# A change to a kernel

A Trainium2 kernel in raw Bass. Each change is traced through the code before it is run; then its result is given, and at the end why.

## The inputs

From the reference program:

~~~python
kernel_name = 'mk_prb_d1_jaxref_r4_610d8c'
~~~

The reference program's inputs, by name, type and shape:

~~~text
L0_attn_x: float32 [1, 2048, 512]
L0_attn_Wq: float32 [512, 512]
L0_attn_Wkv: float32 [512, 256]
L0_attn_Wo: float32 [512, 512]
L0_attn_bo: float32 [512]
L0_ffn_gate_W_packed: int32 [4096, 256]
L0_ffn_gate_scales: float32 [4096, 16]
L0_ffn_up_W_packed: int32 [4096, 256]
L0_ffn_up_scales: float32 [4096, 16]
L0_ffn_down_W_packed: int32 [512, 2048]
L0_ffn_down_scales: float32 [512, 128]
~~~

## The kernel

This version passes the check below. Parts that the changes do not touch are left out, as marked.

~~~python
import math
from contextlib import ExitStack
import numpy as np
import concourse.bass as bass
from concourse import mybir
F32 = mybir.dt.float32
F32R = mybir.dt.float32r
F16 = mybir.dt.float16
BF16 = mybir.dt.bfloat16
I32 = mybir.dt.int32
ALU = mybir.AluOpType
ACT = mybir.ActivationFunctionType
AX = mybir.AxisListType
RMAX = bass.bass_isa.ReduceOp.max
P = 128
T, C = 2048, 512
HEADS, KVH, HD = 16, 4, 32
REP = HEADS // KVH
# ... lines 19 to 21 left out
KT = C // P
CH = 512
NCH = T // CH
TPC = CH // P
NT = T // P
GROUP = 2 * P
NG = MLP // GROUP
WORDS = GROUP * C // 2 // P
SB = WORDS * 2 // BLOCK
assert NG == HEADS
K_FIRST = 3 * 16 * NCH
AUG = 8
NB = 2
XS = 2.0 ** 4
WS = 2.0 ** 8
# ... lines 37 to 42 stand in the diff
GELU_A = 0.044715
SLOTS = 48
PV_LAG = 3
# ... lines 46 to 57 left out
BLOCKS = score_blocks()
# ... lines 59 to 66 left out
assert sum(MAX_PER_SLOT) == NMAX
# ... lines 68 to 70 left out
BLOCKS_BY_TURN = [sum(s <= turn for s in SCORE_SLOTS) for turn in TURN_MAX_AT]
# ... lines 72 to 77 left out
assert max(VALUES_AT) < SLOTS
# ... lines 79 to 82 left out
TURN_W_AT = {31: (0, 0), 32: (0, 1), 36: (1, 0), 37: (1, 1), 41: (2, 0), 42: (2, 1)}
ROW_SUMS_AT = 14
ADD_PARTS_AT, NORMALISE_AT, BIAS_AT = (19, 23), 36, 11
# ... lines 86 to 91 stand in the diff
TURN_FIRST_AT = {(3, 0): 0, (3, 2): 1}
def ffn_pieces():
    out = []
# ... lines 95 to 99 left out
PIECES = ffn_pieces()
assert len(PIECES) == SLOTS
def build(nc, x, Wq, Wkv, Wo, bo, packed, scales, augq, augk, out):
    x_d = x.rearrange("b t c -> (b t) c")
    out_d = out.rearrange("b t c -> (b t) c")
    q_s = nc.dram_tensor("q_parts", [2, HEADS * HD, T], F32, kind="Internal").ap()
    k_s = nc.dram_tensor("k_parts", [2, KVH * HD, T], F32, kind="Internal").ap()
    v_s = nc.dram_tensor("v_parts", [KVH, P, NT, 4 * HD], F16, kind="Internal").ap()
    aug_s = nc.dram_tensor("aug_rows", [HEADS * AUG, T], F32, kind="Internal").ap()
    l_s = nc.dram_tensor("l_parts", [2, LPARTS, T], F32, kind="Internal").ap()
    r_s = nc.dram_tensor("l_recips", [2, T], F32, kind="Internal").ap()
    o_s = nc.dram_tensor("o_heads", [2, HEADS, HD, T], F16, kind="Internal").ap()
    os_s = nc.dram_tensor("column_scales", [2, C], F32, kind="Internal").ap()
    w_s = nc.dram_tensor("wo_tops", [P], F32, kind="Internal").ap()
    with ExitStack() as ctx:
        def sb(name, shape, dt, c=ctx):
            return c.enter_context(nc.sbuf_tensor(name, shape, dt))
        def sem(name):
            return ctx.enter_context(nc.semaphore(name))
        xh = sb("xh", [P, KT, T], F16)
        xl = sb("xl", [P, KT, T], F16)
        acc = sb("acc", [P, NT, C], F32)
        ident = sb("ident", [P, P], F32)
# ... lines 123 to 146 left out
        os_out = sem("os_out")
        with ExitStack() as work:
# ... lines 149 to 153 left out
            wh = [tile(f"wh{b}", [P, 3, 2, C], F16) for b in range(2)]
            wl = [tile(f"wl{b}", [P, 3, 2, C], F16) for b in range(2)]
            cur = [tile(f"cur{b}", [P, 6], F32) for b in range(2)]
            qst = tile("qst", [P, NCH, CH], F32R)
            kst = [tile(f"kst{b}", [P, T], F32R) for b in range(2)]
            vst = tile("vst", [P, NT, 4 * HD], F16)
# ... lines 160 to 163 left out
            p_out = [sem(f"p_out{j}") for j in range(1 + KVH)]
            v_out = sem("v_out")
# ... lines 166 to 175 left out
def output_steps(nc, e, onh, onl, rb):
# ... lines 177 to 196 left out
    def spread_recips(sp, h):
# ... lines 198 to 200 left out
        sp.dma_start(rb[:], r_s[h % 2].rearrange("(c o t) -> c o t", o=1, t=CH).broadcast_to([NCH, HD, CH])
# ... lines 202 to 215 left out
    def output_hi(act, h):
# ... lines 217 to 219 left out
        nc.scalar.activation(onh[:], o3[h % 2][:, 0, :], ACT.Copy).then_inc(ohi_done, 1)
    def output_lo(pool, h):
# ... lines 222 to 224 left out
        nc.gpsimd.tensor_tensor(onl[:], o3[h % 2][:, 0, :], onh[:], ALU.subtract).then_inc(olo_done, 1)
    return load_sums, row_sums, store_recips, spread_recips, add_parts, normalise, output_hi, output_lo
def weight_steps(nc, e, banks):
    packed, ident, sc = e["packed"], e["ident"], e["sc"]
    raw, dec, wf, wh, wl, cur = (e[n] for n in ("raw", "dec", "wf", "wh", "wl", "cur"))
# ... lines 230 to 263 left out
    def turn_weights(pe, m, a, before, maxima):
# ... lines 265 to 269 left out
        for k in range(KT):
            at = a * C + k * P if m < 2 else k * GROUP + a * P
            mm = nc.tensor.transpose(banks[a][:, k * P:(k + 1) * P], wf[:, at:at + P], ident[:])
        mm.then_inc(wturn_done, 1)
    def weights_hi(act, m, a, before, b):
# ... lines 275 to 277 left out
        nc.scalar.activation(wh[b][:, m, a, :], banks[a][:], ACT.Copy,
                             scale=1.0 if m < 2 else cur[b][:, 4 + a:5 + a]).then_inc(wh_done, 1)
    def weights_lo(dve, m, a, before, b):
        dve.wait_ge(wh_done, before * 6 + 2 * m + a + 1)
# ... lines 282 to 287 stand in the diff
    xh, xl, acc, ident, mask_ts, mask_st, sc, tab, oscale, vscale, oback, os_s, os_done, os_out = (
        e[n] for n in ("xh", "xl", "acc", "ident", "mask_ts", "mask_st", "sc", "tab", "oscale", "vscale",
                       "oback", "os_s", "os_done", "os_out"))
    dec, wf, wh, wl, cur, qst, kst, vst, o3 = (
        e[n] for n in ("dec", "wf", "wh", "wl", "cur", "qst", "kst", "vst", "o3"))
    k_in, q_in, p_out, v_out, cur_done = (e[n] for n in ("k_in", "q_in", "p_out", "v_out", "cur_done"))
    with ExitStack() as ctx:
        def sb(name, shape, dt):
            return ctx.enter_context(nc.sbuf_tensor(name, shape, dt))
        def sem(name):
            return ctx.enter_context(nc.semaphore(name))
        xin = [acc[:, i * TPC:(i + 1) * TPC, :] for i in range(2)]
        wqn = acc[:, 2 * TPC:2 * TPC + KT, :]
        sraw = [acc[:, 2 * TPC + KT + m, :] for m in range(3)]
        augs = acc[:, 2 * TPC:2 * TPC + KT, :].rearrange("p k n -> p (k n)")
        augk_in = [t.rearrange("p (c n) -> p c n", n=CH) for t in (dec[:].rearrange("p a w -> p (a w)").bitcast(F32), wf[:])]
        wkv = xl[:, :, (NCH - 1) * CH:].bitcast(F32)
        xt = [[sb(f"xt{part}{i}", [P, KT, CH], F32R) for i in range(2)] for part in range(2)]
        wq = [sb(f"wq{part}", [P, KT, C], F32R) for part in range(2)]
        vst_too = sb("vst_too", [P, NT, 4 * HD], F16)
        wkvs = [t[:].rearrange("p t n -> p (t n)").bitcast(F32R).rearrange("p (k n) -> p k n", k=KT) for t in (vst, vst_too)]
# ... lines 309 to 315 stand in the diff
            at = small[:, used[0]:used[0] + size]
            used[0] += size
            return at.rearrange("p (a b) -> p a b", a=dims[0]) if len(dims) == 2 else at
        stats, mv = table(TPC, 6), table(TPC, 2)
        ve, sd, rs, nt_ = (table(TPC) for _ in range(4))
        big = [table(2 * NG if m < 2 else KT) for m in range(3)]
# ... lines 322 to 336 stand in the diff
        q_lo = sem("q_lo")
        sc_in = sem("sc_in")
# ... lines 339 to 349 left out
        xn_done = sem("xn_done")
        xn_rest = sem("xn_rest")
        turned = sem("turned")
        xthi_done = sem("xthi_done")
        xtlo_done = sem("xtlo_done")
        rs_done = sem("rs_done")
        xh_done = sem("xh_done")
        xl_done = sem("xl_done")
# ... lines 358 to 365 left out
        cleared = sem("cleared")
# ... lines 367 to 373 left out
        os_copied = sem("os_copied")
        NPROJ = 1 + KVH
# ... lines 376 to 378 left out
        load_raw, decode_step, turn_weights, weights_hi, weights_lo = weight_steps(nc, e, w_ps)
        QSCALE = float(np.float32(1 / np.sqrt(np.float32(HD))))
        def as_given(w):
            return w.rearrange("p (r g d) -> p g r d", r=REP, g=KVH)
        def by_heads(w):
            return w.rearrange("p (g r d) -> p g r d", r=REP, g=KVH)
        def wait_stored(eng, n):
            eng.wait_ge(p_out[n % NPROJ], 32 * (n // NPROJ + 1))
        with nc.Block() as block:
            @block.sync
            def _(sp):
                def load_x(c):
                    if c >= 2:
                        sp.wait_ge(turned, KT * (c - 1))
                    sp.dma_start(xin[c % 2], x_d[c * CH:(c + 1) * CH, :].rearrange("(j p) h -> p j h", p=P)
                                 ).then_inc(x_in[c % 2], 16)
                def first_head(c):
                    cols = slice(c * CH, (c + 1) * CH)
                    wait_stored(sp, NPROJ * c)
                    for part, at in ((0, HD), (0, 2 * HD), (1, 3 * HD)):
                        sp.dma_start(kst[0][at:at + HD, cols].bitcast(F32), k_s[part, 0:HD, cols]).then_inc(k_in[0], 16)
                    wait_stored(sp, NPROJ * c + 1)
                    sp.dma_start(qst[0:AUG, c, :].bitcast(F32), aug_s[0:AUG, cols]).then_inc(q_in[c], 16)
                    for part, at in ((0, HD), (1, 2 * HD), (0, 3 * HD)):
                        sp.dma_start(qst[at:at + HD, c, :].bitcast(F32), q_s[part, 0:HD, cols]).then_inc(q_in[c], 16)
                def store_v(c):
# ... lines 405 to 419 stand in the diff
                                 scales[m].rearrange("(t p) b -> p t b", p=P)).then_inc(sc_in, 16)
                sp.dma_start(sraw[2].rearrange("p (k b) -> p k b", k=KT),
# ... lines 422 to 426 left out
                for c in range(NCH):
                    cols = slice(c * CH, (c + 1) * CH)
                    if c + 2 < NCH:
                        load_x(c + 2)
                    for j in range(NPROJ):
                        n = NPROJ * c + j
                        dst = k_s if j == 0 else q_s
                        rows = slice(0, P) if j == 0 else slice((j - 1) * P, j * P)
                        sp.wait_ge(part_lo, n + 1)
                        sp.dma_start(dst[0, rows, cols], ph[n % 2].bitcast(F32)).then_inc(p_out[j], 16)
                        sp.dma_start(dst[1, rows, cols], pl[n % 2].bitcast(F32)).then_inc(p_out[j], 16)
                        if c and j == 1:
                            store_v(c - 1)
# ... lines 440 to 442 left out
                        if (c, j) == (1, 2):
                            sp.wait_ge(aug_out, 16)
                            sp.wait_ge(cleared, CLEARED)
                            first_head(0)
# ... lines 447 to 455 stand in the diff
                    pool.wait_ge(rs_done, c + 1)
                    for j in range(POOL_TILES, TPC):
                        last = nc.gpsimd.tensor_scalar(xin[c % 2][:, j, :], xin[c % 2][:, j, :], mv[:, j, 0:1],
                                                       rs[:, j:j + 1], ALU.subtract, ALU.mult)
                    last.then_inc(xn_rest, 1)
                nc.gpsimd.memset(ident[:], 0.0).then_inc(pool_step, 1)
# ... lines 462 to 464 left out
                nc.gpsimd.affine_select(out=ident[:], in_=ident[:], compare_op=ALU.not_equal, fill=1.0, base=0,
                                        pattern=[[-1, P]], channel_multiplier=1).then_inc(ident_done, 1)
                nc.gpsimd.affine_select(out=mask_ts[:], in_=mask_ts[:], compare_op=ALU.is_ge, fill=-1e30, base=0,
# ... lines 468 to 478 stand in the diff
                    pool.wait_ge(q_hi, k + 1)
                    nc.gpsimd.tensor_tensor(by_heads(wq[1][:, k, :]), as_given(wqn[:, k, :]),
# ... lines 481 to 486 stand in the diff
                    for c in range(NCH):
                        nc.gpsimd.tensor_scalar(kst[b][0:AUG, c * CH:(c + 1) * CH], augk_in[c // 2][0:AUG, c % 2], 1.0,
# ... lines 489 to 498 left out
            @block.tensor
            def _(pe):
# ... lines 501 to 511 stand in the diff
                    mm.then_inc(turned, 1)
                def project(c, j):
                    n = NPROJ * c + j
# ... lines 515 to 520 stand in the diff
                                                  start=(k == 0 and q == 0), stop=(k == KT - 1 and q == 2))
                    mm.then_inc(projected, 1)
                def project_v(c):
                    if c >= 1:
                        pe.wait_ge(v_lo, c)
                    for k in range(KT):
                        for q, (wpart, xpart) in enumerate(TERMS):
                            mm = nc.tensor.matmul(vps[:], wkvs[wpart][:, k, KVH * HD:], xt[xpart][c % 2][:, k, :],
                                                  start=(k == 0 and q == 0), stop=(k == KT - 1 and q == 2))
                    mm.then_inc(v_sum, 1)
                def turn_v(c):
                    pe.wait_ge(vsum_done, c + 1)
                    for j in range(TPC):
# ... lines 534 to 544 stand in the diff
                            pe.wait_ge(q_lo, KT)
# ... lines 546 to 553 stand in the diff
                    project_v(c)
                    if c == NCH - 1:
                        pe.wait_ge(os_done, 1)
                        pe.wait_ge(xl_done, KT * NCH)
                        nc.tensor.transpose(turn[0][0:2 * KT, 0:P], oboth, ident[:]).then_inc(os_turned, 1)
# ... lines 559 to 562 left out
            def _(act):
# ... lines 564 to 566 left out
                def turned_hi(c, k):
                    n = KT * c + k
                    if k == 0 and c >= 2:
                        act.wait_ge(v_sum, c - 1)
                    act.wait_ge(turned, n + 1)
                    nc.scalar.activation(xt[0][c % 2][:, k, :], turn[n % 2][:], ACT.Copy).then_inc(xthi_done, 1)
                    nc.scalar.activation(xh[:, k, c * CH:(c + 1) * CH], turn[n % 2][:], ACT.Copy, scale=XS
                                         ).then_inc(xh_done, 1)
                def values_hi(c):
                    act.wait_ge(v_turned, c + 1)
                    if c == 0:
                        act.wait_ge(vscale_done, 1)
                    if c >= 1:
                        act.wait_ge(v_out, 16 * KVH * c)
# ... lines 581 to 592 stand in the diff
                        n = NPROJ * c + j
                        act.wait_ge(projected, n + 1)
                        if n >= 2:
                            wait_stored(act, n - 2)
                        nc.scalar.activation(ph[n % 2], proj[n % 2][:], ACT.Copy, scale=QSCALE if j else 1.0
# ... lines 598 to 605 stand in the diff
                            for a in range(2):
                                weights_hi(act, TURN_FIRST_AT[c, j], a, 0, 0)
                    act.wait_ge(v_sum, c + 1)
                    if c >= 1:
                        act.wait_ge(v_turned, c)
                    nc.scalar.activation(vsum, vps[:], ACT.Copy).then_inc(vsum_done, 1)
                act.wait_ge(os_turned, 1)
                nc.scalar.activation(orows[0:2 * KT], turn[0][0:2 * KT, 0:P], ACT.Copy).then_inc(os_copied, 1)
# ... lines 614 to 617 left out
            def _(dve):
# ... lines 619 to 622 left out
                    dve.wait_ge(dve_step, steps[0])
                def layer_norm(c):
                    statistics(c)
# ... lines 626 to 637 stand in the diff
                        last = nc.vector.bn_aggr(mv[:, j, :], stats[:, j, :])
                    last.then_inc(stats_done, 1)
                def deviations(c):
                    xc = xin[c % 2]
# ... lines 642 to 650 left out
                    link(nc.vector.tensor_scalar(nt_, nt_, -0.5, 1.5, ALU.mult, ALU.add))
                    nc.vector.tensor_tensor(rs, rs, nt_, ALU.mult).then_inc(rs_done, 1)
                    dve.wait_ge(rs_done, c + 1)
# ... lines 654 to 660 stand in the diff
                    link(nc.vector.scalar_tensor_tensor(dst, idst, -1.0, dst, ALU.mult, ALU.max))
                    link(nc.vector.tensor_scalar(dst, dst, 1 / LIM, LIM, ALU.max, ALU.min))
                    link(nc.vector.tensor_scalar(dst.bitcast(I32), dst.bitcast(I32), 0x7F800000, None, ALU.bitwise_and))
                    link(nc.vector.tensor_scalar(idst.bitcast(I32), dst.bitcast(I32), -1.0, float(254 << 23),
                                                 ALU.mult, ALU.add))
                def row_scales(m):
                    dve.wait_ge(sc_in, 48)
                    if m < 2:
                        src = sraw[m].rearrange("p (t b) -> p t b", b=C // BLOCK)
                        powers(src, big[m], inv[m])
                        link(nc.vector.scalar_tensor_tensor(
                            sc[m][:].rearrange("p g (a b) -> p (g a) b", a=2), src, NIB * WS,
                            inv[m].unsqueeze(2).broadcast_to([P, 2 * NG, C // BLOCK]), ALU.mult, ALU.mult))
# ... lines 674 to 681 left out
                def scale_tables():
                    rows = big[0].rearrange("p (g a) -> p g a", a=2)
                    link(nc.vector.tensor_scalar(tab[:, :, 0:2], rows, float(np.sqrt(GELU_A)) / (XS * WS), None, ALU.mult))
                    link(nc.vector.tensor_scalar(tab[:, :, 2:4], rows, GELU_C / (XS * WS), None, ALU.mult))
# ... lines 686 to 693 left out
                    link(nc.vector.tensor_copy(oboth[:, 0:KT], oscale[:]))
                    nc.vector.tensor_scalar(oboth[:, KT:].bitcast(I32), oscale[:].bitcast(I32), -1.0, float(254 << 23),
                                            ALU.mult, ALU.add).then_inc(os_done, 1)
                    nc.vector.tensor_copy(cur[0][:], tab[:, 0, :]).then_inc(cur_done, 1)
                def turned_lo(c, k):
                    n = KT * c + k
                    dve.wait_ge(xh_done, n + 1)
                    nc.vector.tensor_tensor(xt[1][c % 2][:, k, :], turn[n % 2][:], xt[0][c % 2][:, k, :].bitcast(F32),
                                            ALU.subtract).then_inc(xtlo_done, 1)
                    nc.vector.scalar_tensor_tensor(xl[:, k, c * CH:(c + 1) * CH], turn[n % 2][:], XS,
                                                   xh[:, k, c * CH:(c + 1) * CH], ALU.mult, ALU.subtract
                                                   ).then_inc(xl_done, 1)
                def values_lo(c):
                    dve.wait_ge(v_hi, c + 1)
                    nc.vector.scalar_tensor_tensor(
                        vt[:, :, :, 2, :].rearrange("p j g d -> p (j g) d"), vps[:].rearrange("p (n d) -> p n d", d=HD),
                        vscale[:, 0:1], vt[:, :, :, 0, :].rearrange("p j g d -> p (j g) d"), ALU.mult, ALU.subtract
# ... lines 711 to 717 stand in the diff
                    nc.vector.tensor_reduce(vtop, vmost, AX.X, ALU.max).then_inc(vtop_done, 1)
                def value_scale():
                    dve.wait_ge(vall_done, 1)
                    link(nc.vector.tensor_scalar(vall, vall, 1 / LIM, LIM, ALU.max, ALU.min))
                    link(nc.vector.tensor_scalar(vall.bitcast(I32), vall.bitcast(I32), 0x7F800000, None, ALU.bitwise_and))
                    link(nc.vector.tensor_scalar(vscale[:].bitcast(I32), vall.bitcast(I32), -1.0, float(254 << 23),
                                                 ALU.mult, ALU.add))
                    link(nc.vector.tensor_scalar(vscale[:], vscale[:], VS, None, ALU.mult))
# ... lines 726 to 735 stand in the diff
                        dve.wait_ge(part_hi, n + 1)
                        if n >= 2:
                            wait_stored(dve, n - 2)
                        nc.vector.scalar_tensor_tensor(pl[n % 2], proj[n % 2][:], QSCALE if j else 1.0,
                                                       ph[n % 2].bitcast(F32), ALU.mult, ALU.subtract
# ... lines 741 to 748 stand in the diff
                            deviations(c + 2)
                        if (c, j) in TURN_FIRST_AT:
# ... lines 751 to 764 left out
def main_loop(nc, e):
    q_s, k_s, v_s, aug_s, o_s, l_s, os_s, w_s = (
        e[n] for n in ("q_s", "k_s", "v_s", "aug_s", "o_s", "l_s", "os_s", "w_s"))
    x_d, out_d, bo, raw, dec, wf, sc = (e[n] for n in ("x_d", "out_d", "bo", "raw", "dec", "wf", "sc"))
    xh, xl, acc, ident, mask_ts, mask_st, tab, oback = (
        e[n] for n in ("xh", "xl", "acc", "ident", "mask_ts", "mask_st", "tab", "oback"))
    wh, wl, cur, qst, kst, vst, o3 = (
        e[n] for n in ("wh", "wl", "cur", "qst", "kst", "vst", "o3"))
    Wo, o_out, l_out, on_out, on_done, ohi_done, olo_done, os_out = (
        e[n] for n in ("Wo", "o_out", "l_out", "on_out", "on_done", "ohi_done", "olo_done", "os_out"))
    k_in, v_in, q_in, p_out, v_out, cur_done, wf_done, wturn_done, wl_done = (
        e[n] for n in ("k_in", "v_in", "q_in", "p_out", "v_out", "cur_done", "wf_done", "wturn_done", "wl_done"))
    with ExitStack() as ctx:
# ... lines 778 to 781 left out
        def sem(name):
            return ctx.enter_context(nc.semaphore(name))
# ... lines 784 to 801 left out
        lraw = sb("lraw", [3 * HD, CH], F32)
# ... lines 803 to 809 left out
        wo = [halves[g // 2][:, g % 2, :] for g in range(KVH)]
        woh, wol = (t[0][:, 0:2].rearrange("p m a n -> p (m a) n") for t in (wl, wh))
        freed = [t[:].rearrange("p k t -> p (k t)") for t in (xh, xl)]
        quarters = [freed[0][:, k * T:(k + 1) * T].rearrange("p (g n) -> p g n", g=KVH) for k in range(4)]
        early = [kst[0][:].bitcast(F16)[:, k * T:(k + 1) * T].rearrange("p (g n) -> p g n", g=KVH) for k in range(2)]
        whole = {0: early, 2: quarters[0:2], 3: quarters[2:4]}
        pairs = ([t[0][:, 2] for t in (wh, wl)], [t[:].bitcast(F16).rearrange("p (g n) -> p g n", g=2) for t in raw[0:2]])
# ... lines 817 to 820 left out
        wmost, wleast, wtop, wbest, wscale, yback = (
            sc[0][:, k, 0:width] for k, width in enumerate((KVH, KVH, 1, 1, 1, 1)))
# ... lines 823 to 871 left out
        y_read = sem("y_read")
        out_done = sem("out_done")
# ... lines 874 to 879 stand in the diff
            cols = slice(c * CH, (c + 1) * CH)
            for part in range(2):
# ... lines 882 to 885 left out
        def load_rest(eng, c):
            cols = slice(c * CH, (c + 1) * CH)
            for part in range(2):
                eng.dma_start(out_part(part, c, FULL)[0:(REP - 1) * HD], o_s[part, FULL * REP:LAST, :, cols]
                              .rearrange("r d t -> (r d) t")).then_inc(o_in[c], 16)
        def load_last(eng, part, src):
            for c in range(NCH):
                eng.dma_start(out_part(part, c, KVH - 1)[(REP - 1) * HD:], src[c * HD:(c + 1) * HD, :]
                              ).then_inc(last_in[c], 16)
        def load_x(eng, c):
            tiles = TPC // len(xr[c])
            for k, part in enumerate(xr[c]):
                at = c * CH + k * tiles * P
                eng.dma_start(part, x_d[at:at + tiles * P, :].rearrange("(j p) h -> p j h", p=P)).then_inc(x_back[c], 16)
# ... lines 900 to 910 left out
        with nc.Block() as block:
            @block.sync
            def _(sp):
                def load_k(i, b):
                    for part, at in ((0, HD), (0, 2 * HD), (1, 3 * HD)):
                        sp.dma_start(kst[b][at:at + HD, :].bitcast(F32), k_s[part, bass.ds(i // REP * HD, HD), :]
                                     ).then_inc(k_in[b], 16)
                def load_v(i):
                    sp.dma_start(vst[:], v_s[bass.ds(i // REP, 1)].rearrange("o p t d -> (o p) t d")
                                 ).then_inc(v_in, 16)
                def load_q(i, c):
                    cols = slice(c * CH, (c + 1) * CH)
                    sp.dma_start(qst[0:AUG, c, :].bitcast(F32), aug_s[bass.ds(i * AUG, AUG), cols]).then_inc(q_in[c], 16)
                    for part, at in ((0, HD), (1, 2 * HD), (0, 3 * HD)):
# ... lines 925 to 930 stand in the diff
                for m in range(3):
                    load_raw(sp, m, 1)
                def body(i, par, pair):
# ... lines 934 to 940 left out
                    if i == 0:
                        sp.wait_ge(os_out, 16)
                        for row, src in ((column_inv, os_s[1]), (bias, bo)):
                            sp.dma_start(row, src.rearrange("(o n) -> o n", o=1).broadcast_to([P, C])).then_inc(bias_in, 16)
                    for c in range(NCH):
                        if i == LAST and c == NCH - 2:
                            spread_tops()
                        if i == LAST and c == NCH - 1:
                            sp.wait_ge(wo_lo, KVH)
                            load_x(sp, 0)
# ... lines 951 to 968 left out
                def gather_o(i, c, par):
# ... lines 970 to 973 left out
                    if c == 0 and i == 1:
                        sp.wait_ge(acc_done, after(NT))
                    cols = slice(c * CH, (c + 1) * CH)
                    sp.dma_start(l_s[par, 0:1, cols], oraw[c % 2][VPARTS * HD:VPARTS * HD + 1, :]
                                 ).then_inc(l_out[c % 2], 16)
                    sp.dma_start(l_s[par, 1:LPARTS, cols], lraw[0:(LPARTS - 1) * HD:HD, :]
                                 ).then_inc(l_out[c % 2], 16)
                    for part in range(VPARTS):
                        sp.dma_start(o3[par][c * HD:(c + 1) * HD, part, :],
                                     oraw[c % 2][part * HD:(part + 1) * HD, :]).then_inc(o_out[c % 2], 16)
# ... lines 984 to 987 left out
                def load_early():
                    sp.wait_ge(wf_done, 6 * HEADS)
                    sp.wait_ge(wturn_done, 6 * HEADS)
                    for g in range(KVH):
                        sp.dma_start(wo[g], Wo.rearrange("(r g d) n -> g r d n", r=REP, g=KVH)[g]).then_inc(wo_in, 16)
# ... lines 993 to 996 left out
                    sp.dma_start(column, os_s[0].rearrange("(o n) -> o n", o=1).broadcast_to([P, C])).then_inc(column_in, 16)
# ... lines 998 to 1010 left out
                for n in range(NT):
                    sp.wait_ge(y_read, n + 1)
                    sp.dma_start(out_d[n * P:(n + 1) * P, :], acc[:, n, :]).then_inc(out_done, 16)
                sp.wait_ge(out_done, 16 * NT)
                sp.wait_ge(on_out, 32 * LAST)
            @block.tensor
            def _(pe):
                def down(wave, t, half, dst):
                    g, n = wave // NCH, wave * TPC + t
                    for q in range(3 * half, 3 * half + 3):
# ... lines 1021 to 1028 left out
                        rhs = (wh, wl, wh)[term][g % 2][:, 2, b, :]
                        mm = nc.tensor.matmul(dst[:], lhs, rhs, start=(q == 0), stop=(q == 5))
                    if half:
                        mm.then_inc(down_done, 1)
                def body(i, par, pair):
                    def mlp(s, half):
# ... lines 1035 to 1042 left out
                        for q in range(6 * part + 3 * half, 6 * part + 3 * half + 3):
# ... lines 1044 to 1046 left out
                            lhs = (wh, wl, wh)[term][par][:, m, a, k * P:(k + 1) * P]
                            rhs = (xh, xh, xl)[term][:, k, w * CH:(w + 1) * CH]
                            mm = nc.tensor.matmul(dst[:], lhs, rhs, start=(q == 0), stop=(q == 11))
                        if part and half:
                            mm.then_inc(gate_done if m == 0 else up_done, 1)
                    def maximum(n):
# ... lines 1053 to 1058 left out
                        mm = nc.tensor.matmul(dst[:, 0:cols], qst[:, c, t * P:(t + 1) * P],
                                                 kst[par][:, m * CH:m * CH + cols], start=True, stop=True)
                        mm.then_inc(max_done, 1)
                    def turn_max(c):
# ... lines 1063 to 1066 left out
                        for t in range(TPC):
                            mm = nc.tensor.matmul(score_ps[0:NB, t * P:(t + 1) * P], nmx[:, t, :], identr[:],
                                                  start=True, stop=True)
                        mm.then_inc(maxt_done, 1)
                    def score(n):
                        c, tiles, _ = BLOCKS[n]
# ... lines 1073 to 1075 left out
                        for j, col, tok in tiles:
                            width = CH - tok
                            mm = nc.tensor.matmul(score_ps[:, col:col + width], kst[par][:, j * P:(j + 1) * P],
                                                  qst[:, c, tok:CH], start=True, stop=True,
                                                  skip_group_check=True)
                        mm.then_inc(score_done, 1)
                    def product(bank, g, n, src, of, start):
                        c, tiles, _ = BLOCKS[n]
                        for j, col, tok in tiles:
                            mm = nc.tensor.matmul(
                                bank[g * HD:(g + 1) * HD, tok:CH], vst[:, j, of * HD:(of + 1) * HD],
# ... lines 1087 to 1089 left out
                    def values(batch):
# ... lines 1091 to 1105 left out
                        for k, n in enumerate(blocks):
                            product(o_ps, 0, n, phi, 0, first and k == 0)
                            product(o_ps, 1, n, phi, 2, first and k == 0)
                            mm = product(o_ps, 2, n, plo, 0, first and k == 0)
                            product(o_ps, 3, *ones[k], 1, first and k == 0)
                        if count == 3:
                            mm.then_inc(pv_done, 1)
                        for k in range(count):
                            g = (k + 3) % 4
                            mm = product(o_ps if g == 3 else l_ps, g, *ones[count + k], 1,
                                         first and c > 0 and 0 < k < 4)
                            if k + 4 >= count:
                                mm.then_inc(pv_done, 1)
# ... lines 1119 to 1136 left out
                def project(n, groups):
                    c, t = n // TPC, n % TPC
                    for g in groups:
                        for q, (part, rhs) in enumerate(((0, woh), (0, wol), (1, woh))):
                            mm = nc.tensor.matmul(y_ps[n % len(y_ps)][:], out_part(part, c, g)[:, t * P:(t + 1) * P],
                                                  rhs[:, g, :], start=(g == 0 and q == 0), stop=(g == KVH - 1 and q == 2))
                    if KVH - 1 in groups:
                        mm.then_inc(y_done, 1)
                loop(pe, body)
                first, last = range(KVH - 1), range(KVH - 1, KVH)
                pe.wait_ge(wo_lo, KVH)
# ... lines 1148 to 1172 left out
            def _(act):
                act.wait_ge(pshift_done, 1)
                def body(i, par, pair):
                    def square(n):
# ... lines 1177 to 1179 left out
                        nc.scalar.activation(gl[a][:], gate_ps[:], ACT.Square,
                                             scale=cur[par][:, a:a + 1]).then_inc(square_done, 1)
                    def tanh(n):
                        a = n % 2
                        act.wait_ge(inner_done, i * GU + n + 1)
                        nc.scalar.activation(gl[a][:], gl[a][:], ACT.Tanh,
                                             scale=cur[par][:, 2 + a:3 + a]).then_inc(tanh_done, 1)
# ... lines 1187 to 1195 left out
                    def prob_hi(n):
# ... lines 1197 to 1199 left out
                        nc.scalar.activation(phi[n % PP][:, 0:cols], p32[n % PR][:, 0:cols], ACT.Copy).then_inc(phi_done, 1)
                    def max_rows(c):
                        act.wait_ge(maxt_done, after(i * NCH + c + 1))
                        nc.scalar.activation(qst[0:NB, c, :], score_ps[0:NB, :], ACT.Copy).then_inc(brow_done, 1)
                    def o_copy(c):
# ... lines 1205 to 1209 left out
                        nc.scalar.activation(oraw[c % 2][:], o_ps[:], ACT.Copy).then_inc(oraw_done, 1)
                        if i * NCH + c:
                            act.wait_ge(l_out[(c + 1) % 2], ((i * NCH + c - 1) // 2 + 1) * 16 * L_DMAS)
                        nc.scalar.activation(lraw[:], l_ps[0:3 * HD, :], ACT.Copy).then_inc(oraw_done, 1)
# ... lines 1214 to 1236 left out
                def wo_high(g):
# ... lines 1238 to 1240 left out
                    nc.scalar.activation(woh[:, g, :], wo[g], ACT.Copy, scale=wscale).then_inc(wo_hi, 1)
# ... lines 1242 to 1258 left out
            def _(dve):
                def accumulate(n, bank):
# ... lines 1261 to 1263 left out
                    nc.vector.tensor_tensor(acc[:, n % NT, :], bank[:], before, ALU.add).then_inc(acc_done, 1)
                def body(i, par, pair):
# ... lines 1266 to 1289 left out
                    def causal(n):
                        dve.wait_ge(score_done, i * NBLK + n + 1)
                        for j, col, tok in BLOCKS[n][1]:
                            last = nc.vector.tensor_tensor(score_ps[:, col:col + P], score_ps[:, col:col + P],
                                                           mask_st[:], ALU.add)
                        last.then_inc(masked_done, 1)
# ... lines 1296 to 1321 left out
                    for s in range(SLOTS + 2):
                        if i and s == ROW_SUMS_AT:
                            row_sums(dve, i - 1)
                        last = PIECES[s - 1] if 1 <= s <= SLOTS else ("", 0, 0, 0)
# ... lines 1326 to 1365 left out
                def wo_max(g):
                    dve.wait_ge(wo_in, 16 * KVH)
# ... lines 1368 to 1371 left out
                    if g == KVH - 1:
                        dve.wait_ge(wmax_done, 2 * KVH)
                        nc.vector.scalar_tensor_tensor(wmost, wleast, -1.0, wmost, ALU.mult, ALU.max).then_inc(wmax_done, 1)
                        dve.wait_ge(wmax_done, 2 * KVH + 1)
# ... lines 1376 to 1395 left out
                def scale_sums(c):
                    part = acc[:, c * TPC:(c + 1) * TPC, :]
                    dve.wait_ge(acc_done, after((HEADS - 1) * NT + (c + 1) * TPC))
# ... lines 1399 to 1402 left out
                def add_x(c):
# ... lines 1404 to 1406 left out
                    for k, x in enumerate(xr[c]):
                        part = acc[:, c * TPC + k * tiles:c * TPC + (k + 1) * tiles, :]
                        last = nc.vector.tensor_tensor(part, part, x, ALU.add)
                    last.then_inc(base_done, 1)
# ... lines 1411 to 1413 left out
                nc.vector.tensor_scalar(identr[:], ident[:], 1.0, 1.0, ALU.mult, ALU.mult).then_inc(identr_done, 1)
# ... lines 1415 to 1433 left out
            def _(pool):
                def body(i, par, pair):
                    def prob_lo(n):
# ... lines 1437 to 1439 left out
                        nc.gpsimd.tensor_tensor(plo[n % PP][:, 0:cols], p32[n % PR][:, 0:cols],
                                                phi[n % PP][:, 0:cols], ALU.subtract).then_inc(plo_done, 1)
# ... lines 1442 to 1470 left out
def _alibi_rows():
    start = 2.0 ** (-2.0 ** (-(np.log2(HEADS) - 3.0)))
    pos = np.arange(T, dtype=np.float64)
    rows = np.zeros((HEADS, AUG, T))
# ... lines 1475 to 1480 left out
        rows[i, 2], rows[i, 3] = hi, lo
        rows[i, 4] = _round12(a)
        rows[i, 5] = a - rows[i, 4]
        rows[i, 6] = _round12(c)
        rows[i, 7] = c - rows[i, 6]
# ... lines 1486 to 1507 left out
~~~

## The check

Each version is built for the chip and then run in the instruction-level simulator with its race detector on. The run must end, and the outputs must be finite and agree with the reference within bounds. A version can fail by a data race, a semaphore race, a deadlock, NaN or inf, wrong values, a read of memory that it has not written, or a refusal by the build. The simulator fills memory that was never written with NaN and refuses most reads of bytes that still belong to an earlier tile.

## Change 1, to the kernel above

~~~diff
--- before.py
+++ after.py
@@ -37,6 +37,7 @@
 NIB = 2.0 ** 14
 IS = 2.0 ** -10
 LIM = 2.0 ** 60
+OROWS_AT = C - P
 VS = 2.0 ** 5
 OS = 2.0 ** 8
 GELU_C = 0.7978845608028654
@@ -86,6 +87,7 @@
 OUTPUT_HI_AT, OUTPUT_LO_AT = 38, 39
 WO_MAX_AT, WO_SCALE_AT, WO_HI_AT = (17, 18, 19, 20), 29, (31, 32, 33, 34)
 NORM_STEP = 1
+TURN_X_AT = ({1: (0, 1), 2: (2,), 3: (3,)}, {j: (j,) for j in range(4)})
 SCALES_AT = {(0, 4): 0, (1, 4): 1, (2, 1): 2}
 TABLES_AT = (2, 2)
 DECODE_FIRST_AT = {(2, 4): 0, (3, 0): 1, (3, 2): 2}
@@ -282,6 +284,17 @@
         nc.vector.scalar_tensor_tensor(wl[b][:, m, a, :], banks[a][:], 1.0 if m < 2 else cur[b][:, 4 + a:5 + a],
                                        wh[b][:, m, a, :], ALU.mult, ALU.subtract).then_inc(wl_done, 1)
     return load_raw, decode_step, turn_weights, weights_hi, weights_lo
+def storing_steps(e):
+    v_s, os_s, wh, acc, v_out, os_out = (e[n] for n in ("v_s", "os_s", "wh", "acc", "v_out", "os_out"))
+    vt = wh[1][:, 0:2].rearrange("p m a n -> p (m a n)").rearrange("p (j g a d) -> p j g a d", j=TPC, g=KVH, a=4)
+    orows = acc[:, NT - 1, OROWS_AT:OROWS_AT + P]
+    def store_values(sp, c):
+        for g in range(KVH):
+            sp.dma_start(v_s[g, :, TPC * c:TPC * (c + 1), :],
+                         vt[:, :, g, :, :].rearrange("p j a d -> p j (a d)")).then_inc(v_out, 16)
+    def store_scales(sp):
+        sp.dma_start(os_s.rearrange("r (k p) -> (r k) p", p=P), orows[0:2 * KT]).then_inc(os_out, 16)
+    return vt, orows, store_values, store_scales
 def preamble(nc, e):
     (x_d, Wq, Wkv, scales, augq, augk, q_s, k_s, v_s, aug_s) = (
         e[n] for n in ("x_d", "Wq", "Wkv", "scales", "augq", "augk", "q_s", "k_s", "v_s", "aug_s"))
@@ -309,7 +322,7 @@
         ph = [o3[0][:, i, :].bitcast(F32R) for i in range(2)]
         pl = [o3[0][:, 2, :].bitcast(F32R), wl[1][:, 0].rearrange("p a n -> p (a n)").bitcast(F32R)]
         vsum = wh[1][:, 2].rearrange("p a n -> p (a n)").bitcast(F32)
-        vt = wh[1][:, 0:2].rearrange("p m a n -> p (m a n)").rearrange("p (j g a d) -> p j g a d", j=TPC, g=KVH, a=4)
+        vt, orows, store_values, _ = storing_steps(e)
         small, used = acc[:, NT - 1, :], [0]
         def table(*dims):
             size = int(np.prod(dims))
@@ -322,15 +335,19 @@
         inv = [table(2 * NG if m < 2 else KT) for m in range(3)]
         rr = table(2 * NG)
         rmax, rall, rinv = (table(1) for _ in range(3))
-        oboth, orows = table(2 * KT), table(P)
+        oboth = table(2 * KT)
         vmost, vleast = table(KT), table(KT)
         vtop, vall = table(1), table(1)
+        assert used[0] <= OROWS_AT
         turn = [ctx.enter_context(nc.psum_tensor(f"turn{i}", [P, CH], F32)) for i in range(2)]
         proj = [ctx.enter_context(nc.psum_tensor(f"proj{i}", [P, CH], F32)) for i in range(2)]
         w_ps = [ctx.enter_context(nc.psum_tensor(f"w_ps{i}", [P, CH], F32)) for i in range(2)]
         vps = ctx.enter_context(nc.psum_tensor("vps", [P, CH], F32))
+        first_ps = (*turn, *w_ps)
+        x_half = [sem(f"x_half{i}") for i in range(2)]
         x_in = [sem(f"x_in{i}") for i in range(2)]
-        w_in = sem("w_in")
+        wkv_in = sem("wkv_in")
+        wq_in = sem("wq_in")
         kv_hi = sem("kv_hi")
         kv_lo = sem("kv_lo")
         q_hi = sem("q_hi")
@@ -405,15 +422,16 @@
                     sp.wait_ge(v_lo, c + 1)
                     if c == 0:
                         sp.wait_ge(vt_filled, 2)
-                    for g in range(KVH):
-                        sp.dma_start(v_s[g, :, TPC * c:TPC * (c + 1), :],
-                                     vt[:, :, g, :, :].rearrange("p j a d -> p j (a d)")).then_inc(v_out, 16)
-                load_x(0)
+                    store_values(sp, c)
+                for h in range(2):
+                    rows = slice(h * TPC // 2, (h + 1) * TPC // 2)
+                    sp.dma_start(xin[0][:, rows, :], x_d[h * CH // 2:(h + 1) * CH // 2, :].rearrange("(j p) h -> p j h", p=P)
+                                 ).then_inc(x_half[h], 16)
+                sp.dma_start(wkv, Wkv.rearrange("(k p) n -> p k n", p=P)).then_inc(wkv_in, 16)
                 for h in range(2):
                     sp.dma_start(augk_in[h][0:AUG], augk[:, h * 2 * CH:(h + 1) * 2 * CH].rearrange("p (c n) -> p c n", n=CH)
                                  ).then_inc(augk_loaded, 16)
-                sp.dma_start(wkv, Wkv.rearrange("(k p) n -> p k n", p=P)).then_inc(w_in, 16)
-                sp.dma_start(wqn, Wq.rearrange("(k p) n -> p k n", p=P)).then_inc(w_in, 16)
+                sp.dma_start(wqn, Wq.rearrange("(k p) n -> p k n", p=P)).then_inc(wq_in, 16)
                 load_x(1)
                 for m in range(2):
                     sp.dma_start(sraw[m].rearrange("p (t b) -> p t b", b=C // BLOCK),
@@ -447,9 +465,6 @@
                             first_head(1)
                         if c >= 2 and j == 2:
                             first_head(c)
-                store_v(NCH - 1)
-                sp.wait_ge(os_copied, 1)
-                sp.dma_start(os_s.rearrange("r (k p) -> (r k) p", p=P), orows[0:2 * KT]).then_inc(os_out, 16)
             @block.gpsimd
             def _(pool):
                 def normalise(c):
@@ -468,11 +483,9 @@
                                         pattern=[[-1, P]], channel_multiplier=1).then_inc(pool_step, 1)
                 nc.gpsimd.affine_select(out=mask_st[:], in_=mask_st[:], compare_op=ALU.is_ge, fill=-1e30, base=0,
                                         pattern=[[1, P]], channel_multiplier=-1).then_inc(pool_step, 1)
-                for b in range(2):
-                    nc.gpsimd.memset(kst[b][0:HD, :].bitcast(F32), 0.0).then_inc(cleared, 1)
-                nc.gpsimd.memset(qst[0:HD, :, :].bitcast(F32), 0.0).then_inc(cleared, 1)
                 nc.gpsimd.memset(vt[:, :, :, 1, :], 1.0).then_inc(vt_filled, 1)
                 nc.gpsimd.memset(vt[:, :, :, 3, :], 0.0).then_inc(vt_filled, 1)
+                nc.gpsimd.memset(qst[0:HD, :, :].bitcast(F32), 0.0).then_inc(cleared, 1)
                 pool.wait_ge(kv_hi, 1)
                 nc.gpsimd.tensor_tensor(wkvs[1], wkv, wkvs[0].bitcast(F32), ALU.subtract).then_inc(kv_lo, 1)
                 for k in range(KT):
@@ -481,6 +494,8 @@
                                             by_heads(wq[0][:, k, :]).bitcast(F32), ALU.subtract).then_inc(q_lo, 1)
                 pool.wait_ge(vtop_done, 1)
                 nc.gpsimd.partition_all_reduce(vall, vtop, P, RMAX).then_inc(vall_done, 1)
+                for b in range(2):
+                    nc.gpsimd.memset(kst[b][0:HD, :].bitcast(F32), 0.0).then_inc(cleared, 1)
                 pool.wait_ge(augk_loaded, 32)
                 pool.wait_ge(cleared, CLEARED)
                 for b in range(2):
@@ -501,11 +516,10 @@
                 def turn_x(c, k):
                     n = KT * c + k
                     if k == 0:
-                        pe.wait_ge(xn_done, c + 1)
+                        pe.wait_ge(xn_done, TPC + c)
                         if c >= 2:
                             pe.wait_ge(xn_rest, c - 1)
-                    if n >= 2:
-                        pe.wait_ge(xl_done, n - 1)
+                    pe.wait_ge(xl_done, n - 1 if n >= KT + 2 else k + 1)
                     for j in range(TPC):
                         mm = nc.tensor.transpose(turn[n % 2][:, j * P:(j + 1) * P],
                                                  xin[c % 2][:, j, k * P:(k + 1) * P], ident[:])
@@ -515,6 +529,8 @@
                     if n >= 2:
                         pe.wait_ge(part_lo, n - 1)
                     for k in range(KT):
+                        if n == 0:
+                            pe.wait_ge(xtlo_done, k + 1)
                         for q, (wpart, xpart) in enumerate(TERMS):
                             lhs = wkvs[wpart][:, k, 0:KVH * HD] if j == 0 else wq[wpart][:, k, (j - 1) * P:j * P]
                             mm = nc.tensor.matmul(proj[n % 2][:], lhs, xt[xpart][c % 2][:, k, :],
@@ -534,11 +550,16 @@
                         mm = nc.tensor.transpose(vps[:, j * P:(j + 1) * P], vsum[:, j * P:(j + 1) * P], ident[:])
                     mm.then_inc(v_turned, 1)
                 pe.wait_ge(ident_done, 1)
-                for k in range(KT):
-                    turn_x(0, k)
+                for j in range(TPC):
+                    pe.wait_ge(xn_done, j + 1)
+                    for k in range(KT):
+                        mm = nc.tensor.transpose(first_ps[k][:, j * P:(j + 1) * P], xin[0][:, j, k * P:(k + 1) * P], ident[:])
+                        if j == TPC - 1:
+                            mm.then_inc(turned, 1)
                 for c in range(NCH):
-                    pe.wait_ge(xtlo_done, KT * (c + 1))
-                    if c == 0:
+                    if c:
+                        pe.wait_ge(xtlo_done, KT * (c + 1))
+                    else:
                         pe.wait_ge(kv_lo, 1)
                     for j in range(NPROJ):
                         if c == 0 and j == 1:
@@ -546,8 +567,8 @@
                         project(c, j)
                         if c and j == 0:
                             turn_v(c - 1)
-                        if c + 1 < NCH and j >= 1:
-                            turn_x(c + 1, j - 1)
+                        for k in TURN_X_AT[c > 0].get(j, ()) if c + 1 < NCH else ():
+                            turn_x(c + 1, k)
                         if (c, j) in TURN_FIRST_AT:
                             for a in range(2):
                                 turn_weights(pe, TURN_FIRST_AT[c, j], a, 0, None)
@@ -581,12 +602,16 @@
                     nc.scalar.activation(vt[:, :, :, 0, :], vps[:].rearrange("p (j g d) -> p j g d", j=TPC, g=KVH),
                                          ACT.Copy, scale=vscale[:, 0:1]).then_inc(v_hi, 1)
                 root(0)
-                act.wait_ge(w_in, 32)
+                act.wait_ge(wkv_in, 16)
                 nc.scalar.activation(wkvs[0], wkv, ACT.Copy).then_inc(kv_hi, 1)
                 for k in range(KT):
-                    turned_hi(0, k)
+                    act.wait_ge(turned, k + 1)
+                    nc.scalar.activation(xt[0][0][:, k, :], first_ps[k][:], ACT.Copy).then_inc(xthi_done, 1)
+                act.wait_ge(wq_in, 16)
                 for k in range(KT):
                     nc.scalar.activation(by_heads(wq[0][:, k, :]), as_given(wqn[:, k, :]), ACT.Copy).then_inc(q_hi, 1)
+                for k in range(KT):
+                    nc.scalar.activation(xh[:, k, 0:CH], first_ps[k][:], ACT.Copy, scale=XS).then_inc(xh_done, 1)
                 root(1)
                 for c in range(NCH):
                     for j in range(NPROJ):
@@ -598,8 +623,8 @@
                                              ).then_inc(part_hi, 1)
                         if c and j == 0:
                             values_hi(c - 1)
-                        if c + 1 < NCH and j >= 1:
-                            turned_hi(c + 1, j - 1)
+                        for k in TURN_X_AT[c > 0].get(j, ()) if c + 1 < NCH else ():
+                            turned_hi(c + 1, k)
                         if c + 2 < NCH and j == NORM_STEP + 1:
                             root(c + 2)
                         if (c, j) in TURN_FIRST_AT:
@@ -626,12 +651,15 @@
                     deviations(c)
                 def statistics(c):
                     xc = xin[c % 2]
-                    dve.wait_ge(x_in[c % 2], 16 * (c // 2 + 1))
+                    if c:
+                        dve.wait_ge(x_in[c % 2], 16 * ((c + 1) // 2))
                     for j in range(TPC):
+                        if c == 0 and j % 2 == 0:
+                            dve.wait_ge(x_half[j // 2], 16)
                         last = nc.vector.bn_stats(stats[:, j, :], xc[:, j, :])
                     link(last)
                     if c:
-                        dve.wait_ge(xn_done, c)
+                        dve.wait_ge(xn_done, TPC + c - 1)
                     if c >= 3:
                         dve.wait_ge(xn_rest, c - 2)
                     for j in range(TPC):
@@ -654,7 +682,10 @@
                     for j in range(TPC if c < 2 else POOL_TILES):
                         last = nc.vector.tensor_scalar(xc[:, j, :], xc[:, j, :], mv[:, j, 0:1], rs[:, j:j + 1],
                                                        ALU.subtract, ALU.mult)
-                    last.then_inc(xn_done, 1)
+                        if c == 0:
+                            last.then_inc(xn_done, 1)
+                    if c:
+                        last.then_inc(xn_done, 1)
                 def powers(src, dst, idst):
                     link(nc.vector.tensor_reduce(dst, src, AX.X, ALU.max))
                     link(nc.vector.tensor_reduce(idst, src, AX.X, ALU.min))
@@ -711,7 +742,7 @@
                     ).then_inc(v_lo, 1)
                 def value_bound():
                     wv = wkv[:, :, KVH * HD:]
-                    dve.wait_ge(w_in, 32)
+                    dve.wait_ge(wkv_in, 16)
                     link(nc.vector.tensor_reduce(vmost, wv, AX.X, ALU.max))
                     link(nc.vector.tensor_reduce(vleast, wv, AX.X, ALU.min))
                     link(nc.vector.scalar_tensor_tensor(vmost, vleast, -1.0, vmost, ALU.mult, ALU.max))
@@ -726,10 +757,15 @@
                     nc.vector.tensor_scalar(oback[:], vall, 1 / VS, None, ALU.mult).then_inc(vscale_done, 1)
                 layer_norm(0)
                 for k in range(KT):
-                    turned_lo(0, k)
+                    dve.wait_ge(xthi_done, k + 1)
+                    nc.vector.tensor_tensor(xt[1][0][:, k, :], first_ps[k][:], xt[0][0][:, k, :].bitcast(F32),
+                                            ALU.subtract).then_inc(xtlo_done, 1)
                 value_bound()
                 layer_norm(1)
-                value_scale()
+                for k in range(KT):
+                    dve.wait_ge(xh_done, k + 1)
+                    nc.vector.scalar_tensor_tensor(xl[:, k, 0:CH], first_ps[k][:], XS, xh[:, k, 0:CH],
+                                                   ALU.mult, ALU.subtract).then_inc(xl_done, 1)
                 for c in range(NCH):
                     for j in range(NPROJ):
                         n = NPROJ * c + j
@@ -741,8 +777,10 @@
                                                        ).then_inc(part_lo, 1)
                         if c and j == 0:
                             values_lo(c - 1)
-                        if c + 1 < NCH and j >= 1:
-                            turned_lo(c + 1, j - 1)
+                        for k in TURN_X_AT[c > 0].get(j, ()) if c + 1 < NCH else ():
+                            turned_lo(c + 1, k)
+                        if (c, j) == (0, 3):
+                            value_scale()
                         if c + 2 < NCH and j == NORM_STEP:
                             statistics(c + 2)
                         if c + 2 < NCH and j == NORM_STEP + 1:
@@ -874,6 +912,7 @@
         load_raw, decode_step, turn_weights, weights_hi, weights_lo = weight_steps(nc, e, pair_ps)
         (load_sums, row_sums, store_recips, spread_recips, add_parts, normalise, output_hi, output_lo
          ) = output_steps(nc, e, onh, onl, rb)
+        _, _, store_values, store_scales = storing_steps(e)
         FULL = KVH - 1
         FULL_DMAS = (2, 4, 2, 2)
         def load_full(eng, c):
@@ -925,6 +964,8 @@
                         sp.dma_start(qst[at:at + HD, c, :].bitcast(F32), q_s[part, bass.ds(i * HD, HD), cols]).then_inc(q_in[c], 16)
                 for seeded in SEEDED:
                     sp.sem_inc(seeded, 1)
+                store_values(sp, NCH - 1)
+                store_scales(sp)
                 sp.wait_ge(v_out, 16 * KVH * NCH)
                 for stored in p_out:
                     sp.wait_ge(stored, 32 * NCH)
~~~

### Trace

1. The hunks, in order.
- Constants: `OROWS_AT = C - P` = 384; `TURN_X_AT`.
- `storing_steps`: `vt`, `orows` at `acc[:, 15, 384:512]`, two store helpers.
- Preamble tables: `orows` leaves `table`; `first_ps = (*turn, *w_ps)`; semaphores `x_half`, `wkv_in`, `wq_in`.
- SP: chunk 0 loaded in halves; the last `store_v` and the `os_s` store removed.
- Pool: memsets of `qst`, `kst` reordered.
- PE: new waits in `turn_x`, `project`; chunk 0 transposed into `first_ps`.
- ACT: chunk 0 copies read `first_ps`; split weight waits.
- DVE: `x_in`, `x_half`, `xn_done` counts; chunk 0 low parts; `value_scale` moved to (0, 3).
- `main_loop` SP: `store_values(sp, 3)`, `store_scales(sp)`.

2. Sizes. KT = 4, NCH = 4, TPC = 4, NT = 16, NPROJ = 5, NG = 16. No PSUM tensor is added: `turn`, `proj`, `w_ps`, `vps` stay at 7 banks. Does `used[0]` stay under 384? stats 24, mv 8, four tables 16, big 68, inv 68, rr 32, 3, oboth 8, vmost and vleast 8, 2: total 237. The assert holds, and `orows` overlaps no table.

3. `x_in` counts. `x_in[0]` now receives chunk 2 only; `x_in[1]` chunks 1 and 3. The wait `16 * ((c + 1) // 2)` gives 16, 16, 32 for c = 1, 2, 3, which matches. Chunk 3 is issued after `turned >= 8`, when chunk 1 is consumed. Each `x_half[h]` has one DMA, rows 2h to 2h+1, waited at j = 0 and 2. `load_x(2)` waits `turned >= 4`, the last transpose out of `xin[0]`; the Trainium skill, "PSUM — Partial Sum Buffer", states that matmuls complete in program order, so all sixteen reads are done.

4. `xn_done`. Chunk 0 gives 1 to 4, chunk c gives 4 + c. `turn_x` waits `TPC + c`: 5, 6, 7. `statistics(c)` waits `TPC + c - 1`: 4, 5, 6, the previous chunk's last increment. All agree. Per-tile waits `j + 1` guard the first transposes.

5. Split weight semaphores. `wkv_in` has one DMA; ACT waits 16 before `wkvs[0]`, `value_bound` waits 16, Pool reads after `kv_hi`. `wq_in >= 16` precedes the `wq[0]` copies, and Pool's read of `wqn` follows `q_hi`. `wkv` aliases `xl` chunk 3, written only at c = 2, far behind `kv_lo` through PE.

6. `turned` for chunk 0. Increment k+1 sits on the transpose (j = 3, k), the last write to bank `first_ps[k]`. ACT reads that bank after `turned >= k + 1`; later transposes go to other banks. No PE conflict.

7. Do ACT and DVE meet in one `first_ps` bank? Four accesses per bank k: A1 (`xt[0]` copy, `xthi_done`), D1 (`xt[1]` subtract, `xtlo_done`), A2 (`xh` copy, `xh_done`), D2 (`xl`, `xl_done`).
- A1 before D1: `dve.wait_ge(xthi_done, k + 1)`. Ordered.
- A2 before D2: `dve.wait_ge(xh_done, k + 1)`. Ordered.
- D1 against A2: ACT's stream between A1 and A2 holds `act.wait_ge(wq_in, 16)` and four `wq[0]` copies. That wait is on a DMA that SP issues with no printed wait on DVE. No line waits on `xtlo_done` before `nc.scalar.activation(xh[:, k, 0:CH], first_ps[k][:], ...)`. `root(1)` comes after A2. On DVE, D1 waits only for A1.

In the old `turned_lo`, both DVE reads followed `dve.wait_ge(xh_done, n + 1)`, that is both ACT reads; the diff drops that order for chunk 0. Both accesses are reads of a whole bank, all 128 partitions. The Trainium skill, "PSUM — Partial Sum Buffer", states that two engines on the same bank and quadrant at once collide, a ScalarE read with a VectorE read included, and that the bank must be guarded by semaphore. So D1(k) and A2(k) are an unordered pair on banks `turn[0]`, `turn[1]`, `w_ps[0]`, `w_ps[1]`. The time taken by the `wq` copies separates them in practice but is not an order. This is a PSUM bank conflict that nothing closes.

8. Reuse of `first_ps`. `turn_x(1, k)`: n = 4, 5 take `k + 1` = 1, 2, which are D2 on `turn[0]`, `turn[1]`; D2 follows A2 by `xh_done` and follows D1 on DVE. n = 6 takes `n - 1` = 5, the `xl_done` of n = 4 in the same bank; n = 7 takes 6. The counts run on from 4 as before. `w_ps` is rewritten at (3, 0), behind `xl_done` waits of 14 and more that PE has already passed.

9. `project(0, 0)` waits `xtlo_done >= k + 1` per k, which implies `xthi_done`, plus `kv_lo >= 1`. For c ≥ 1 the wait `4 * (c + 1)` needs all four turns of that chunk: at c = 0 the schedule gives k = 0, 1 at j = 1, then 2, then 3; later j = 0 to 3. Four turns each, consistent on the three engines.

10. Deadlock? PE at (0, 1) needs `q_lo >= 4`: Pool needs `kv_hi` and `q_hi`, which ACT supplies without DVE beyond chunk 0. `turn_x(1, 0)` needs `xn_done >= 5`: `layer_norm(1)` needs `root(1)`, after A2, which has no DVE wait. D2 follows. `turn_x(1, 1)` needs `xl_done >= 2`, reached before the loop. `value_scale` at (0, 3) needs `vall_done`, from `vtop_done` in `value_bound`. `values_hi(0)` at (1, 0) waits `vscale_done`, given earlier. No cycle appears.

11. `xt` reuse with the earlier turn. `turned_hi(2, 0)` now runs at (1, 0) and writes `xt[0][0]` after `v_sum >= 1`, the last PE read of chunk 0; `project_v(0)` precedes on PE. `turned_lo` follows through `xh_done`. `turn_x(2, 0)` at (1, 0) waits `xn_rest >= 1`; the Pool lines calling `normalise` are left out.

12. Pool order. The `kst` memsets still precede `pool.wait_ge(cleared, CLEARED)`, three increments as before, and SP waits the same count before `first_head(0)`. The `vt` memsets still give `vt_filled` 2.

13. Moved stores. Removed with them: `v_lo >= 4` and `os_copied >= 1`. They now stand in the `nc.Block()` of `main_loop`; whether the block end before it orders the engines is not settled here. `v_out` still reaches 16 × 4 × 4 = 256. The same question covers later writes to `wh[1]` and `acc[:, 15]` against these DMA reads; those waits are not printed. The verdict does not rest on this.

14. Weighing. The counts in steps 3, 4, 8 and 9 close, and the build has nothing new to refuse. Step 7 leaves a pair with no semaphore path in either direction, in printed lines, early in the preamble, whatever the schedule. Step 13 is only a possible later race of the same kind. The forecast is a PSUM bank conflict between DVE's `xt[1][0]` read and ACT's `xh` read of `first_ps[k]`, reported as a data race.

Verdict before the run: it fails with a data race (chance of passing: 22 in 100).

### Result

The version failed with a data race.

~~~text
PsumBankConflict: PSUM bank conflict (core 0): Activation READ(turn0) and the earlier DVE READ(turn0) both use PSUM bank 0, partitions 0-31, and nothing orders them: the earlier instruction is DVE instruction #20 and engine Activation is only synchronized with DVE instructions through #19.
Prior Instruction I-902 : DVE TensorTensor wait:S[xthi_done]>=1 out=[dt.float32r@xt10_set:[[2048, 128], [1, 512]]] in=[dt.float32@turn0_set:[[512, 128], [1, 512]], dt.float32@xt00_set:[[2048, 128], [1, 512]]] op=AluOpType.subtract  update:S[xtlo_done]++1
Current Instruction I-724 : ACT Activation out=[dt.float16@xh_set:[[8192, 128], [1, 512]]] in=[dt.float32@turn0_set:[[512, 128], [1, 512]], 0, 16, 0] func=ActivationFunctionType.Copy  update:S[xh_done]++1
~~~

## Trying a fix

Step 7 found this: DVE instruction #20 is D1(0) on turn0, updating xtlo_done; the ACT activation is A2(0), updating xh_done, synchronized only through #19. A2(k) has to wait for xtlo_done >= k + 1, in all four banks of first_ps.

~~~diff
--- before.py
+++ after.py
@@ -612,4 +612,5 @@
                     nc.scalar.activation(by_heads(wq[0][:, k, :]), as_given(wqn[:, k, :]), ACT.Copy).then_inc(q_hi, 1)
                 for k in range(KT):
+                    act.wait_ge(xtlo_done, k + 1)
                     nc.scalar.activation(xh[:, k, 0:CH], first_ps[k][:], ACT.Copy, scale=XS).then_inc(xh_done, 1)
                 root(1)
~~~

Each D1(k) supplies count k + 1 of xtlo_done, so the wait orders it before A2(k) in every bank. D1 needs only layer_norm(0) and A1, both behind ACT work already issued, so no cycle forms. No count changes. The remaining risk is step 13: the stores moved into main_loop read wh[1] and acc[:, 15], and the waits before their later writers are not printed. Chance of passing: 80 in 100.

The patched version passed the check.

The pass confirms that the missing wait was the fault the check met, and this one hunk, tested alone on the failing version, cures it; it was not run on a chip. The wait adds no more order than each bank needs, and gives up only the chance that `xh` copy k runs before DVE's subtract k. The moved stores of step 13 raised no complaint, though their later writers' waits stand in left-out lines.

## Why change 1 failed

The deciding rule comes from the Trainium skill, "PSUM — Partial Sum Buffer": two engines may not use one bank and quadrant at once, reads against reads included. Before the change, the wait on `xh_done` at the top of `turned_lo` put both DVE reads after both ACT reads.

A chip would be harmed whenever the two reads overlap, as that page reports a collision error and wrong data for colliding readers; whether they overlap on a chip is not run.

The trace in hindsight. The forecast was right, and step 7 decided it. One detail of step 8 is false: before (3, 0) the highest printed `xl_done` wait on PE is 14, from `turn_x(3, 3)`, not "14 and more", since the wait for `KT * NCH` comes after `project_v(3)`; its conclusion stands, as 14 is past the 4 that D2 gives. Step 7's remark that the `wq` copies separate the two reads "in practice" is a guess about timing, not run. Steps 11 and 13 rested on left-out lines. The patched version keeps the moved stores without the `v_lo` and `os_copied` waits and the same `xn_rest` wait, so the doubt of step 13 is no second fault for the check; that pass settles nothing about the chip.

To carry over. When a change splits or reorders the accesses of two engines to one PSUM bank, list every read and write per bank and quadrant and find a semaphore path for each cross-engine pair, read against read included.
